# A change to a kernel

A Trainium2 kernel in raw Bass. Each change is traced through the code before it is run; then its result is given, and at the end why.

## The inputs

From the reference program:

~~~python
kernel_name = 'mk_perceiver_d2_seqx_r4_3369b1'
~~~

The reference program's inputs, by name, type and shape:

~~~text
x: float32 [2, 256, 256]
ctx_768: float32 [2, 4096, 192]
L0_xattn_Wq: float32 [256, 1024]
L0_xattn_Wk: float32 [192, 1024]
L0_xattn_Wv: float32 [192, 1024]
L0_xattn_Wo: float32 [1024, 256]
L0_xattn_bo: float32 [256]
L0_xattn_q_down: float32 [256, 32]
L0_xattn_q_up: float32 [32, 1024]
L0_xattn_q_alpha: float32 [1]
L0_xattn_k_down: float32 [192, 32]
L0_xattn_k_up: float32 [32, 1024]
L0_xattn_k_alpha: float32 [1]
L0_xattn_v_down: float32 [192, 32]
L0_xattn_v_up: float32 [32, 1024]
L0_xattn_v_alpha: float32 [1]
L0_xattn_o_down: float32 [1024, 32]
L0_xattn_o_up: float32 [32, 256]
L0_xattn_o_alpha: float32 [1]
L0_xattn_Wk_ipa: float32 [192, 1024]
L0_xattn_Wv_ipa: float32 [192, 1024]
L0_attn_W_in: float32 [1288, 256]
L0_attn_b_in: float32 [1288]
L0_attn_conv_w: float32 [768, 4]
L0_attn_conv_b: float32 [768]
L0_attn_dt_bias: float32 [8]
L0_attn_A_log: float32 [8]
L0_attn_D: float32 [8]
L0_attn_norm_w: float32 [512]
L0_attn_W_out: float32 [256, 512]
L0_attn_b_out: float32 [256]
L0_ffn_gate_w: float32 [8, 256]
L0_ffn_w_gate: float32 [8, 128, 256]
L0_ffn_w_up: float32 [8, 128, 256]
L0_ffn_w_down: float32 [8, 256, 128]
L1_xattn_Wq: float32 [256, 256]
L1_xattn_bq: float32 [256]
L1_xattn_Wk: float32 [192, 256]
L1_xattn_bk: float32 [256]
L1_xattn_Wv: float32 [192, 256]
L1_xattn_bv: float32 [256]
L1_xattn_Wo: float32 [256, 256]
L1_xattn_bo: float32 [256]
L1_xattn_ln_gamma: float32 [256]
L1_xattn_ln_beta: float32 [256]
L1_attn_w_q: float32 [256, 256]
L1_attn_w_k: float32 [256, 256]
L1_attn_w_v: float32 [256, 256]
L1_attn_w_o: float32 [256, 256]
L1_ffn_gate_w: float32 [8, 256]
L1_ffn_beta: float32 [8]
L1_ffn_gate_proj_w: float32 [8, 256, 512]
L1_ffn_up_proj_w: float32 [8, 256, 512]
L1_ffn_down_proj_w: float32 [8, 512, 256]
L1_ffn_shared_gate_w: float32 [1, 256, 512]
L1_ffn_shared_up_w: float32 [1, 256, 512]
L1_ffn_shared_down_w: float32 [1, 512, 256]
~~~

## The kernel

This version passes the check below. Parts that the changes do not touch are left out, as marked.

~~~python
from contextlib import ExitStack
import numpy as np
import concourse.bass as bass
from concourse import mybir
from concourse.alu_op_type import AluOpType as ALU
F32 = mybir.dt.float32
F32R = mybir.dt.float32r
U32 = mybir.dt.uint32
ACT = mybir.ActivationFunctionType
AX = mybir.AxisListType.X
P = 128
B = 2
L = 256
D = 256
T = B * L
TT = T // P
DC = D // P
CD = 192
CB = CD - P
N = 4096
KT = N // P
# ... lines 22 to 29 left out
        self.ones = self.sbuf(ctx, "ones", [P, P])
        self.psum = ctx.enter_context(nc.psum_tensor("psum_banks", [P, 8, BANK], F32))
        self.context_parts = nc.dram_tensor("ctx_parts", (B, 3, P, N), F32, kind="Internal").ap()
    def sbuf(self, ctx, name, shape, dtype=F32, side=None):
        return ctx.enter_context(self.nc.sbuf_tensor(self.unused(name), shape, dtype, side=side or "left"))
    def sem(self, ctx, name, lasting=False):
        semaphore = (self.program if lasting else ctx).enter_context(self.nc.semaphore(self.unused(name)))
        if not lasting:
            assert semaphore.num not in self.counted, "a semaphore that hasn't been cleared since its last use"
            self.counted.add(semaphore.num)
        return semaphore
# ... lines 41 to 46 left out
            def _(pool):
                for first, last in zip(firsts, lasts):
                    pool.sem_clear(range(first, last + 1))
# ... lines 50 to 62 left out
            def _(sp):
                sp.dma_start(core.x[:, :, :],
                             core.args["x"].rearrange("b (t p) d -> p (b t) d", p=P)).then_inc(x_in, 16)
                start_large(sp)
                sp.wait_ge(x_in, 16)
            @block.scalar
            def _(act):
                start_small(act)
            @block.gpsimd
            def _(pool):
                pool.memset(core.ident[:, :], 0.0).then_inc(zeroed, 1)
                pool.memset(core.ones[:, :], 1.0)
                pool.wait_ge(zeroed, 1)
                pool.affine_select(out=core.ident[:, :], in_=core.ident[:, :], compare_op=ALU.not_equal, fill=1.0,
                                   base=0, pattern=[[-1, P]], channel_multiplier=1)
def layernorm_transposed(core, xnT, tag, meanwhile=None, rows=None):
    nc, psum = core.nc, core.psum
# ... lines 80 to 94 left out
            def _(sp):
                if meanwhile:
                    meanwhile(sp)
# ... lines 98 to 114 left out
            def _(act):
                act.wait_ge(has_moments, TT + 1)
                act.activation(std[:, :], moments[:, :, 1], ACT.Sqrt, bias=eps[:, :]).then_inc(has_std, 1)
                act.wait_ge(transposed, TT)
                act.activation(xnT[:, 0, :], psum[:, 0, :], ACT.Copy)
# ... lines 120 to 130 left out
QUADS = H0 // 4
RANK = 32
IPA = 4
SCALE0 = HD0 ** -0.5
CHUNK = 512
CHUNKS = N // CHUNK
STEPS = KT // 2
# ... lines 138 to 170 left out
    nc, psum = core.nc, core.psum
# ... lines 172 to 185 left out
            def _(sp):
                for i, w in enumerate((wk, wv)):
                    sp.wait_ge(lo_ready, 2 * i + 2)
                    sp.dma_start(w_parts[i], w[:, :, :].bitcast(F32)).then_inc(parts_stored, 16)
# ... lines 190 to 228 left out
            def _(act):
                for j, n in enumerate("kv"):
                    out = wk if n == "k" else wv
                    for c in range(2):
                        act.wait_ge(summed, 4 * j + 2 * c + 2)
                        act.activation(out[:, 2 * c, :], raw[n][:, c, :], ACT.Copy).then_inc(hi_ready, 1)
def l0_queries(core, wq, xnT, qT, last, tokens):
    nc, psum = core.nc, core.psum
# ... lines 237 to 241 left out
            def _(sp):
                for dst, src in last.pairs:
                    sp.dma_start(dst, src).then_inc(last.arrived, 16)
                for step in range(tokens.SLOTS):
                    tokens.start(sp, step)
# ... lines 247 to 256 left out
            def _(dve):
                for j in range(PAIRS):
                    dve.wait_ge(q_done, j + 1)
                    dve.tensor_copy(qT[:, j, :], psum[:, j % 4, :]).then_inc(q_kept, 1)
# ... lines 261 to 271 left out
        at = quad % QUADS * QW0
        sp.dma_start(self.wv_q[:, :, :].bitcast(F32), self.w_parts[1, :, :, at:at + QW0]).then_inc(self.wv_in, 16)
def own_half(chunk, parity):
    rows = slice(CB, P) if parity == 0 else slice(0, CB)
# ... lines 276 to 285 left out
    s.arrived = core.sem(ctx, "ipa_in")
    return s
def l0_last_weights_and_context(core, last, qT, p_ipaT, parts_stored, first_w, tokens, started, cA_hi, cA_lo, cB):
    nc, psum = core.nc, core.psum
    HK = H0 * IPA
    G, SLOTS, STEPS_C = tokens.G, tokens.SLOTS, tokens.STEPS
# ... lines 292 to 305 left out
        k_done = core.sem(ctx, "k_ipa_done")
        k_ready = core.sem(ctx, "k_ipa_ready")
        sT_done = core.sem(ctx, "sT_ipa_done")
        sT_kept = core.sem(ctx, "sT_ipa_kept")
        s_done = core.sem(ctx, "s_ipa_done")
# ... lines 311 to 330 left out
            def _(pool):
                pool.memset(k_block[:, :, :, :], 0.0).then_inc(consts, 1)
# ... lines 333 to 467 left out
class ContextLoads:
    G = 4
    SLOTS = 4
    STEPS = KT // G
    def __init__(self, core, ctx, b):
        self.core, self.b = core, b
        self.tok = core.sbuf(ctx, f"ctx_tok_b{b}", [P, self.SLOTS, self.G, 2 * P])
        self.arrived = [core.sem(ctx, f"ctx_arrived{i}_b{b}") for i in range(self.SLOTS)]
    def start(self, sp, step):
        rows = slice(step * self.G * P, (step + 1) * self.G * P)
        slot = step % self.SLOTS
# ... lines 479 to 524 left out
def l0_attention(core, keep, late, first_w, cA_hi, cA_lo, cB, qT, p_ipaT):
    nc, psum = core.nc, core.psum
    QW = 4 * HD0
# ... lines 528 to 530 left out
    SLOTS = 4
# ... lines 532 to 543 left out
        keys = core.sbuf(ctx, "keys", [P, 2, 2, N], F32R)
        values = core.sbuf(ctx, "values", [P, KT, QW])
# ... lines 546 to 552 left out
        probs = core.sbuf(ctx, "probs", [P, SLOTS, 2, 2, L])
        sums = core.sbuf(ctx, "sums", [P, 2, 2, L])
        raw = core.sbuf(ctx, "raw_out", [P, 2, L])
        sem = lambda n: core.sem(ctx, n)
# ... lines 557 to 559 left out
        k_done, v_done = sem("k_done"), sem("v_done")
        k_hi = sem("k_hi")
        k_lo = sem("k_lo")
        v_kept = sem("v_kept")
# ... lines 564 to 572 left out
        s_done = sem("scores_done")
        p_ready = sem("probs_ready")
        pv_done = sem("pv_done")
# ... lines 576 to 1097 left out
        cA_hi = core.sbuf(late, "cA_hi", [P, N], F32R, side="right")
        cA_lo = core.sbuf(late, "cA_lo", [P, N], F32R, side="right")
        cB = core.sbuf(late, "cB", [P, N], F32R, side="right")
# ... lines 1101 to 1117 left out
XT = DIN // P
CT = XT + 2
# ... lines 1120 to 1124 left out
    nc, psum = core.nc, core.psum
    with ExitStack() as ctx:
        turned = core.sem(ctx, tag + "_w_turned")
        kept = [core.sem(ctx, f"{tag}_w_kept{i}") for i in range(2)]
# ... lines 1129 to 1139 left out
            def _(act):
                for i, (src, dst) in enumerate(items):
                    if i % 2 == 0:
                        rows, cols = src.shape
                        act.wait_ge(turned, i + 1)
                        act.activation(dst, psum[0:cols, i % 8, 0:rows], ACT.Copy).then_inc(kept[0], 1)
            @block.vector
            def _(dve):
                for i, (src, dst) in enumerate(items):
                    if i % 2 == 1:
                        rows, cols = src.shape
                        dve.wait_ge(turned, i + 1)
                        dve.tensor_copy(dst, psum[0:cols, i % 8, 0:rows]).then_inc(kept[1], 1)
# ... lines 1153 to 1155 left out
    arrived = [core.sem(ctx, f"{tag}_arrived{i}", lasting=True) for i in range(2)]
# ... lines 1157 to 1162 left out
        def _(sp):
            start(sp, 0)
        @block.scalar
        def _(act):
            start(act, 1)
# ... lines 1168 to 1171 left out
        def _(sp):
            for semaphore, count in loads:
                sp.wait_ge(semaphore, count)
# ... lines 1175 to 1177 left out
    nc, psum = core.nc, core.psum
# ... lines 1179 to 1197 left out
            def _(pool):
                pool.memset(xpad[:, :, :, 0:TAPS - 1], 0.0).then_inc(padded, 1)
# ... lines 1200 to 1263 left out
    nc, psum = core.nc, core.psum
# ... lines 1265 to 1348 left out
            def _(act):
                for u in range(UNITS):
                    act.wait_ge(gap_ready, 2 * u + 2)
                    if u >= 2:
                        act.wait_ge(mix_ready, u - 1)
                    act.activation(decay[:, u % 2, :], gap[:, u % 2, :], ACT.Exp).then_inc(decay_ready, 1)
# ... lines 1355 to 1381 left out
    nc, psum = core.nc, core.psum
    with ExitStack() as ctx:
        sq = core.sbuf(ctx, "y_squared", [P, XT, T])
# ... lines 1385 to 1388 left out
        squared = core.sem(ctx, "y_squared_ready")
# ... lines 1390 to 1397 left out
            def _(pool):
                pool.memset(eps[:, :], SSM_EPS).then_inc(biased, 1)
                for c in range(1, XT, 2):
                    pool.tensor_tensor(s.y[:, c, :], s.y[:, c, :], s.z[:, c, :], ALU.mult).then_inc(gated, 1)
                pool.tensor_tensor(core.x[:, :, :], core.x[:, :, :], s.b_out[:, None, :].to_broadcast([P, TT, D]),
                                   ALU.add).then_inc(biased, 1)
# ... lines 1404 to 1458 left out
    s.arrived = core.sem(ctx, "ssm_arrived", lasting=True)
# ... lines 1460 to 1501 left out
    s.bias = core.sbuf(ctx, tag + "_beta", [P, EX])
    s.arrived = core.sem(ctx, tag + "_gate_in")
# ... lines 1504 to 1510 left out
def route(core, xnT, w, beta, top, weight, tag, sort=None):
    nc, psum = core.nc, core.psum
    with ExitStack() as ctx:
        gate, bias, gate_in, loads = w.gate, w.bias, w.arrived, w.loads
# ... lines 1515 to 1519 left out
        index = core.sbuf(ctx, tag + "_index", [P, TT, 8], U32)
# ... lines 1521 to 1536 left out
            def _(pool):
                pool.iota(number[:, :], pattern=[[1, EX]], base=0, channel_multiplier=0,
                          allow_small_or_imprecise_dtypes=True).then_inc(numbered, 1)
                if sort is not None:
                    sort_constants(pool, sort, numbered)
# ... lines 1542 to 1555 left out
            def _(act):
                act.wait_ge(logit_ready, 1)
                act.activation(e[:, :, :], logit[:, :, :], ACT.Exp, scale=-1.0).then_inc(exp_ready, 1)
# ... lines 1559 to 1616 left out
    s.arrived = core.sem(ctx, "l1w_first_arrived", lasting=True)
# ... lines 1618 to 1625 left out
    nc, psum, a = core.nc, core.psum, core.args
# ... lines 1627 to 1655 left out
                def _(sp):
                    for dst, src in w_l1.pairs:
                        sp.dma_start(dst, src).then_inc(w_l1.arrived, 16)
# ... lines 1659 to 1696 left out
                def _(act):
                    for e in range(EX):
                        act.wait_ge(gate_done, e + 1)
                        if e >= 2:
                            act.wait_ge(hidden_ready, e - 1)
                        act.activation(act_gate[:, e % 2, :], psum[:, 2, :], ACT.Silu).then_inc(silu_ready, 1)
# ... lines 1703 to 1726 left out
MT = M1 // P
# ... lines 1728 to 1731 left out
RAW_SLOTS = 3
# ... lines 1733 to 1744 left out
    s.arrived = [core.sem(ctx, f"moe1_w_arrived{i}", lasting=True) for i in range(RAW_SLOTS)]
# ... lines 1746 to 1759 left out
    s.before = core.sbuf(ctx, "tokens_before", [P, P])
# ... lines 1761 to 1768 left out
    s.slot = core.sbuf(ctx, "choice_slot", [P, CHOICES], U32)
# ... lines 1770 to 1784 left out
def l1_mixture(core, s):
    nc, psum, a = core.nc, core.psum, core.args
    with ExitStack() as ctx:
# ... lines 1788 to 1793 left out
        w_gu, wd, arrived = s.w_gu, s.wd, s.arrived
# ... lines 1795 to 1809 left out
        sem = lambda n: core.sem(ctx, "moe1_" + n)
# ... lines 1811 to 1823 left out
        routed, _ = routed_weights(core)
# ... lines 1825 to 1840 left out
        with nc.Block() as block:
# ... lines 1842 to 2090 left out
            def _(pool):
                def split_down(lot):
                    slot, raw = lot % 2, lot % RAW_SLOTS
# ... lines 2094 to 2110 left out
H1, HD1 = 16, 16
GROUP = 4
GROUPS = H1 // GROUP
GD = GROUP * HD1
VW = HD1 + 1
HEAD_PAIRS = H1 // 2
SCALE1 = HD1 ** -0.5
NORM_EPS = 1e-12
def l1x_queries(core, s, first):
    nc, psum = core.nc, core.psum
    with ExitStack() as ctx:
# ... lines 2122 to 2124 left out
        sq = core.sbuf(ctx, "q1_squared", [P, TT, D])
        ss = core.sbuf(ctx, "q1_sum_squares", [P, TT])
        norm = core.sbuf(ctx, "q1_norm", [P, TT])
# ... lines 2128 to 2132 left out
        squared = core.sem(ctx, "q1_ss_ready")
# ... lines 2134 to 2141 left out
            def _(sp):
                for c in range(C_SLOTS):
                    load_context_parts(sp, core, 0, s.c, c)
                sp.wait_ge(s.arrived, 16 * len(s.pairs))
# ... lines 2146 to 2160 left out
            def _(pool):
                pool.memset(qn[:, :, :, 3, :], 0.0).then_inc(padded, 1)
# ... lines 2163 to 2197 left out
def l1x_weights(core, s, first):
    nc = core.nc
    with ExitStack() as ctx:
        raw = first.raw
        hi = core.sem(ctx, "wkv1_hi")
        with nc.Block() as block:
            @block.sync
            def _(sp):
                with nc.allow_non_contiguous_dma(reason="vectors of a few hundred elements as columns"):
                    for dst, src in s.pairs:
                        sp.dma_start(dst, src).then_inc(s.arrived, 16)
            @block.scalar
            def _(act):
                act.wait_ge(first.arrived, 16 * len(first.pairs))
                for c in range(2):
                    act.activation(s.wkv[:, 2 * c, :], raw[:, c, :, :].rearrange("p k n -> p (k n)"),
                                   ACT.Copy).then_inc(hi, 1)
            @block.vector
            def _(dve):
                for c in range(2):
                    dve.wait_ge(hi, c + 1)
                    dve.tensor_tensor(s.wkv[:, 2 * c + 1, :], raw[:, c, :, :].rearrange("p k n -> p (k n)"),
                                      s.wkv[:, 2 * c, :].bitcast(F32), ALU.subtract)
C_SLOTS = 3
C_PARTS_AT = 210912
def context_part_buffers(core, ctx):
    c = Tiles()
    c.parts = core.nc.alloc_sbuf_tensor_at(core.unused("c1_parts"), [P, 3, C_SLOTS, CHUNK], F32R, offset=C_PARTS_AT)
    c.arrived = [[core.sem(ctx, f"c1_arrived{i}_b{b}") for i in range(C_SLOTS)] for b in range(B)]
    return c
def load_context_parts(sp, core, b, c, n):
# ... lines 2229 to 2240 stand in the diff
        sem = lambda n: core.sem(ctx, n)
        k_done = sem("k1_done")
        k_hi = sem("k1_hi")
        k_lo = sem("k1_lo")
        squared = sem("k1_squared_ready")
        v_done = sem("v1_done")
        v_kept = sem("v1_kept")
        n_done = sem("k1_norms_done")
        n_read = sem("k1_norms_read")
        n_step = sem("k1_norm_step")
        pairs_padded = sem("k_pairs_padded")
        sq_summed = sem("k1_squares_summed")
# ... lines 2253 to 2284 stand in the diff
                                             start=n == 0, stop=n == len(passes) - 1)
                        last.then_inc(k_done, 1)
                def project_values(c, slot):
                    for half in range(2):
                        pe.wait_ge(v_kept, c * 2 + half + 1)
                        for j in range(2):
                            g = 2 * half + j
                            for n, (part, operand) in enumerate(passes):
                                last = pe.matmul(psum[:, 4 + half, j * D:(j + 1) * D], operand[:, slot, g * P:(g + 1) * P],
                                                 s.wkv[:, part, D:2 * D], start=n == 0, stop=n == len(passes) - 1)
                        last.then_inc(v_done, 1)
                def sum_squares(c):
                    pe.wait_ge(sq_summed, c + 1)
                    pe.wait_ge(n_read, c + 1)
# ... lines 2299 to 2301 left out
                    last.then_inc(n_done, 1)
                pe.sem_inc(n_done, 1)
                for c in range(CHUNKS):
                    project_keys(c, c % SLOTS)
                    if c >= 1:
                        sum_squares(c - 1)
                    project_values(c, c % SLOTS)
                sum_squares(CHUNKS - 1)
            @block.scalar
# ... lines 2311 to 2324 stand in the diff
                        keys_hi(c, d)
                    for d in range(2):
                        squares(c, d)
                act.wait_ge(n_read, CHUNKS + 2)
# ... lines 2329 to 2354 stand in the diff
                for c in range(CHUNKS):
                    for d in range(2):
# ... lines 2357 to 2382 stand in the diff
        sem = lambda n: core.sem(ctx, n)
        s_done = sem("scores1_done")
        p_ready = sem("probs1_ready")
        pv_done = sem("pv1_done")
        kept = sem("o1_kept")
# ... lines 2388 to 2405 stand in the diff
                    kt = step % KT
                    act.wait_ge(s_done, step + 1)
                    if step >= PROB_SLOTS:
                        act.wait_ge(pv_done, step - PROB_SLOTS + 1)
                    bank = 2 + 2 * (step % 3)
                    act.activation(probs[:, step % PROB_SLOTS, :, :], psum[:, bank:bank + 2, :].rearrange("p t (a q) -> p (t a) q", q=L),
                                   ACT.Exp, scale=inv_norm[:, kt:kt + 1]).then_inc(p_ready, 1)
# ... lines 2413 to 2442 stand in the diff
                    if step + 2 < STEPS1:
                        scores(step + 2)
                    weigh(step)
def l1x_output(core, s, w_self, w_mixture):
    nc, psum = core.nc, core.psum
    with ExitStack() as ctx:
        inv = core.sbuf(ctx, "o1_inv", [P, TT, H1])
        o = core.sbuf(ctx, "o1", [P, TT, D])
# ... lines 2451 to 2457 left out
        sem = lambda n: core.sem(ctx, n)
# ... lines 2459 to 2461 left out
        with nc.Block() as block:
            @block.sync
            def _(sp):
                for dst, src in w_self.pairs:
                    sp.dma_start(dst, src).then_inc(w_self.arrived, 16)
                _, shared = routed_weights(core)
                fetch_expert(w_mixture, sp, 0, shared, 0)
                clear_slots(w_mixture, sp)
            @block.gpsimd
            def _(pool):
                pool.memset(w_mixture.zeros[:, :], 0.0).then_inc(w_mixture.zeros_ready, 1)
                pool.memset(eps[:, :], LN_EPS).then_inc(qp_biased, 1)
                pool.tensor_tensor(s.Qp[:, :, :], s.Qp[:, :, :], s.bo[:, None, :].to_broadcast([P, TT, D]),
                                   ALU.add).then_inc(qp_biased, 1)
# ... lines 2476 to 2529 left out
            def _(act):
                act.wait_ge(chain, 3 * TT)
                act.wait_ge(qp_biased, 1)
                act.activation(std[:, :], moments[:, :, 1], ACT.Sqrt, bias=eps[:, :]).then_inc(std_ready, 1)
def l1_cross_attention(core, ctx, first):
    s = Tiles()
    s.Qp = core.sbuf(ctx, "Qp", [P, TT, D])
    s.q_parts = core.sbuf(ctx, "q1_parts_turned", [P, HEAD_PAIRS, T], F32R)
    s.wkv = core.sbuf(ctx, "wkv1", [P, SPLITS, 2 * D], F32R)
    s.bk = core.sbuf(ctx, "bk1", [P, DC])
    s.bv = core.sbuf(ctx, "bv1", [P, D])
# ... lines 2541 to 2543 left out
    s.wo = core.sbuf(ctx, "wo1", [P, DC, D])
    s.o_raw = core.sbuf(ctx, "o_raw1", [P, GROUPS, T])
    a = core.args
    s.arrived = core.sem(ctx, "l1w_arrived", lasting=True)
    s.pairs = [(s.bk[:, :], columns(a["L1_xattn_bk"])),
               (s.bv[:, :], broadcast_rows(a["L1_xattn_bv"], P)),
               (s.bo[:, :], broadcast_rows(a["L1_xattn_bo"], P)),
               (s.gamma[:, :], broadcast_rows(a["L1_xattn_ln_gamma"], P)),
# ... lines 2552 to 2570 stand in the diff
def l1_self_attention_weights(core, ctx):
    a, s = core.args, Tiles()
    s.cos = core.sbuf(ctx, "rope_cos_t", [P, 2, HD1])
    s.sin = core.sbuf(ctx, "rope_sin_t", [P, 2, HD1])
    s.raw = core.sbuf(ctx, "self_raw", [P, 4, DC, D])
    s.arrived = core.sem(ctx, "self_w_arrived", lasting=True)
    s.pairs = [(s.raw[:, i, :, :], a[f"L1_attn_w_{n}"].rearrange("(c p) n -> p c n", p=P)) for i, n in enumerate("qkvo")]
    s.pairs += [(s.cos[:, :, :], a["rope_cos"].rearrange("(t p) d -> p t d", p=P)),
                (s.sin[:, :, :], a["rope_sin"].rearrange("(t p) d -> p t d", p=P))]
    s.loads = [(s.arrived, 16 * len(s.pairs))]
    return s
def l1_self_attention(core, s):
    nc, psum = core.nc, core.psum
    with ExitStack() as ctx:
# ... lines 2585 to 2599 left out
        with ExitStack() as mid:
# ... lines 2601 to 2603 left out
            parts = core.sbuf(mid, "qk_self_parts", [P, TT, 2, H1, 4, HD1])
            sem = lambda n: core.sem(mid, n)
            qk_done, v_done, rotated, summed, v_kept = (sem(n) for n in ("qk_done", "vself_done", "qk_rotated_step", "qk_summed", "v_self_kept"))
            hi_ready, hi_spread, lo_ready, padded = (sem(n) for n in ("qk_self_hi_ready", "qk_self_hi_spread", "qk_self_lo_ready", "qk_self_padded"))
            turned, kept = sem("qk_self_turned"), [sem("qk_self_kept_act"), sem("qk_self_kept_dve")]
# ... lines 2609 to 2614 left out
            with nc.Block() as block:
# ... lines 2616 to 2675 left out
                def _(dve):
# ... lines 2677 to 2688 left out
                    def split(t):
                        whole = qk[:, t, :].rearrange("p (h d) -> p h d", d=HD1)
# ... lines 2691 to 2706 left out
        QT = L // P
# ... lines 2708 to 2711 left out
        probs = core.sbuf(ctx, "self_probs", [P, 4, GROUP, L])
        neg_max = core.sbuf(ctx, "self_neg_max", [P, TT, HEAD_PAIRS, 2])
        neg_turned = core.sbuf(ctx, "self_neg_max_turned", [H1, T], F32R)
        o_raw = core.sbuf(ctx, "self_o_raw", [P, GROUPS, T])
# ... lines 2716 to 2718 left out
        sem = lambda n: core.sem(ctx, n)
        s_done, max_ready, neg_ready, p_ready, pv_done, kept, inv_ready, o_ready, back, o_turned, oT_ready, y_done = (
# ... lines 2721 to 2724 left out
        SLOTS = 3
        def bank_of(i):
            return 2 + 2 * (i % SLOTS)
        with nc.Block() as block:
# ... lines 2729 to 2737 left out
            def _(pe):
                def scores(i):
                    item, bank = items[i], bank_of(i)
                    if i >= SLOTS:
                        other = items[i - SLOTS]
# ... lines 2743 to 2749 left out
                    else:
                        kind, b, x, y = item
                        g, at = (y, x) if kind == "top" else (x, y)
                        if kind == "exp":
                            pe.wait_ge(neg_in[b], 16 * HEAD_PAIRS)
                        tile, whole = slice(b * L + at * P, b * L + (at + 1) * P), slice(b * L, (b + 1) * L)
# ... lines 2756 to 2847 left out
        stored = core.sem(ctx, "stored")
        with nc.Block() as block:
            @block.sync
            def _(sp):
                sp.dma_start(out.rearrange("b (t p) d -> p (b t) d", p=P), core.x[:, :, :]).then_inc(stored, 16)
                sp.wait_ge(stored, 16)
def perceiver(nc, args, out):
    with ExitStack() as ctx:
        core = Core(nc, ctx, args)
# ... lines 2857 to 2882 left out
    for name, value in {**inputs, "rope_cos": cos, "rope_sin": sin}.items():
        value = np.ascontiguousarray(value)
# ... lines 2885 to 2890 left out
~~~

## The check

Each version is built for the chip and then run in the instruction-level simulator with its race detector on. The run must end, and the outputs must be finite and agree with the reference within bounds. A version can fail by a data race, a semaphore race, a deadlock, NaN or inf, wrong values, a read of memory that it has not written, or a refusal by the build. The simulator fills memory that was never written with NaN and refuses most reads of bytes that still belong to an earlier tile.

## Change 1, to the kernel above

~~~diff
--- before.py
+++ after.py
@@ -2229,12 +2229,25 @@
     for i in range(3):
         sp.dma_start(c.parts[:, i, n % C_SLOTS, :].bitcast(F32),
                      core.context_parts[b, i, :, n * CHUNK:(n + 1) * CHUNK]).then_inc(c.arrived[b][n % C_SLOTS], 16)
-def l1x_keys_values(core, b, s, keys, values, inv_norm, k_ready):
+K_SLOTS = 2
+def keep_values_half(dve, core, s, b, c, half, bank, v_done, v_kept):
+    dve.wait_ge(v_done, c * 2 + half + 1)
+    for j in range(2):
+        last = dve.tensor_tensor(
+            s.values[b][:, :, bass.ds(c * 4 + 2 * half + j, 1), :, 0:HD1].rearrange("p g a h d -> p (g a) h d"),
+            core.psum[:, bank, j * D:(j + 1) * D].rearrange("p (g h d) -> p g h d", h=GROUP, d=HD1),
+            s.bv[:, :].rearrange("p (g h d) -> p g h d", h=GROUP, d=HD1), ALU.add)
+    last.then_inc(v_kept, 1)
+def store_keys(sp, s, b, c, stored):
+    sp.dma_start(s.k_parts[b, :, :, :, c * CHUNK:(c + 1) * CHUNK].rearrange("a d p n -> p a d n"),
+                 s.k_staged[:, c % K_SLOTS, :, :, :].bitcast(F32)).then_inc(stored, 16)
+def l1x_keys_values(core, s, inv_norm, k_ready, stored):
     nc, psum = core.nc, core.psum
     G = 4
     SLOTS = C_SLOTS
+    staged = s.k_staged
     cA_hi, cA_lo, cB = (s.c.parts[:, i, :, :] for i in range(3))
-    arrived = s.c.arrived[b]
+    arrived = s.c.arrived[0]
     with ExitStack() as ctx:
         sq = core.sbuf(ctx, "k1_squared", [P, 2, CHUNK])
         norm = core.sbuf(ctx, "k1_norm", [P, KT])
@@ -2253,32 +2266,33 @@
         with nc.Block() as block:
             @block.gpsimd
             def _(pool):
-                pool.memset(values[:, :, :, :, HD1], 1.0)
-                pool.memset(s.values_flat[:, GROUPS * KT * GROUP * VW:], 0.0)
-                if b == 0:
-                    for half in range(2):
-                        pool.memset(s.k_pairs[:, half, :, :].bitcast(F32), 0.0).then_inc(pairs_padded, 1)
+                for b in range(B):
+                    pool.memset(s.values[b][:, :, :, :, HD1], 1.0)
+                    pool.memset(s.values_flat[b][:, GROUPS * KT * GROUP * VW:], 0.0)
+                for half in range(2):
+                    pool.memset(s.k_pairs[:, half, :, :].bitcast(F32), 0.0).then_inc(pairs_padded, 1)
                 for c in range(CHUNKS):
                     pool.wait_ge(squared, c * 2 + 4)
                     pool.tensor_tensor(sq[:, 0, :], sq[:, 0, :], sq[:, 1, :], ALU.add).then_inc(sq_summed, 1)
             @block.sync
             def _(sp):
-                for c in range(SLOTS, CHUNKS):
-                    sp.wait_ge(v_done, 2 * (c - SLOTS + 1))
-                    load_context_parts(sp, core, b, s.c, c)
-                    if c == CHUNKS // 2 + 2:
-                        if b == 0:
-                            sp.wait_ge(pairs_padded, 2)
-                        sp.wait_ge(k_hi, CHUNKS * 2)
-                        sp.wait_ge(k_lo, CHUNKS * 2 + 4)
-                        load_key_pairs(sp, s, keys, 0, 0, k_ready)
+                for c in range(CHUNKS):
+                    sp.wait_ge(k_lo, 2 * c + 4)
+                    store_keys(sp, s, 0, c, stored)
+                    if c + SLOTS < CHUNKS:
+                        sp.wait_ge(v_done, 2 * (c + 1))
+                        load_context_parts(sp, core, 0, s.c, c + SLOTS)
+                    if c == CHUNKS // 2:
+                        sp.wait_ge(pairs_padded, 2)
+                        sp.wait_ge(stored, CHUNKS // 2 * 16)
+                        load_key_pairs(sp, s, 0, 0, 0, k_ready)
             @block.tensor
             def _(pe):
                 passes = ((0, cA_hi), (1, cA_hi), (0, cA_lo), (2, cB), (3, cB))
                 def project_keys(c, slot):
                     pe.wait_ge(arrived[slot], (c // SLOTS + 1) * 48)
                     for d in range(2):
-                        pe.wait_ge(k_lo, c * 4 + 2 * d + 2)
+                        pe.wait_ge(k_lo, c * 2 + d + 1)
                         pe.wait_ge(squared, c * 2 + d + 1)
                         for n, (part, operand) in enumerate(passes):
                             last = pe.matmul(psum[:, 2 + d, :], s.wkv[:, part, d * P:(d + 1) * P], operand[:, slot, :],
@@ -2311,14 +2325,14 @@
             def _(act):
                 act.sem_inc(squared, 2)
                 def keys_hi(c, d):
+                    if c >= K_SLOTS:
+                        act.wait_ge(stored, (c - K_SLOTS + 1) * 16)
                     act.wait_ge(k_done, c * 2 + d + 1)
-                    for half in range(2):
-                        rows = slice(GD * half, GD * (half + 1))
-                        act.activation(keys[rows, 2 * d + half, bass.ds(c * CHUNK, CHUNK)], psum[rows, 2 + d, :],
-                                       ACT.Identity, bias=s.bk[rows, d:d + 1]).then_inc(k_hi, 1)
+                    act.activation(staged[:, c % K_SLOTS, 0, d, :], psum[:, 2 + d, :], ACT.Identity,
+                                   bias=s.bk[:, d:d + 1]).then_inc(k_hi, 1)
                 def squares(c, d):
                     act.wait_ge(n_done, c + 1)
-                    act.wait_ge(k_lo, c * 4 + 2 * d + 6)
+                    act.wait_ge(k_lo, c * 2 + d + 3)
                     act.activation(sq[:, d, :], psum[:, 2 + d, :], ACT.Square, bias=s.bk[:, d:d + 1]).then_inc(squared, 1)
                 for c in range(CHUNKS):
                     for d in range(2):
@@ -2329,26 +2343,14 @@
                 act.activation(norm[:, :], inv_norm[:, :], ACT.Sqrt).then_inc(n_step, 1)
             @block.vector
             def _(dve):
-                dve.sem_inc(k_lo, 4)
+                dve.sem_inc(k_lo, 2)
                 dve.sem_inc(v_kept, 2)
                 dve.sem_inc(n_read, 2)
                 def keys_lo(c, d):
-                    for half in range(2):
-                        rows, other = slice(GD * half, GD * (half + 1)), slice(GD * (1 - half), GD * (2 - half))
-                        dve.wait_ge(k_hi, c * 4 + 2 * d + half + 1)
-                        cols = bass.ds(c * CHUNK, CHUNK)
-                        dve.scalar_tensor_tensor(keys[other, 2 * d + half, cols], psum[rows, 2 + d, :],
-                                                 s.bk[rows, d:d + 1], keys[rows, 2 * d + half, cols].bitcast(F32),
-                                                 ALU.add, ALU.subtract).then_inc(k_lo, 1)
-                def keep_values(c):
-                    for half in range(2):
-                        dve.wait_ge(v_done, c * 2 + half + 1)
-                        for j in range(2):
-                            last = dve.tensor_tensor(
-                                values[:, :, bass.ds(c * G + 2 * half + j, 1), :, 0:HD1].rearrange("p g a h d -> p (g a) h d"),
-                                psum[:, 4 + half, j * D:(j + 1) * D].rearrange("p (g h d) -> p g h d", h=GROUP, d=HD1),
-                                s.bv[:, :].rearrange("p (g h d) -> p g h d", h=GROUP, d=HD1), ALU.add)
-                        last.then_inc(v_kept, 1)
+                    dve.wait_ge(k_hi, c * 2 + d + 1)
+                    dve.scalar_tensor_tensor(staged[:, c % K_SLOTS, 1, d, :], psum[:, 2 + d, :], s.bk[:, d:d + 1],
+                                             staged[:, c % K_SLOTS, 0, d, :].bitcast(F32), ALU.add,
+                                             ALU.subtract).then_inc(k_lo, 1)
                 def keep_norms(c):
                     dve.wait_ge(n_done, c + 2)
                     dve.tensor_copy(inv_norm[:, bass.ds(c * G, G)], psum[:, 6 + c % 2, 0:G]).then_inc(n_read, 1)
@@ -2357,26 +2359,238 @@
                         keys_lo(c, d)
                     if c >= 1:
                         keep_norms(c - 1)
-                    keep_values(c)
+                    for half in range(2):
+                        keep_values_half(dve, core, s, 0, c, half, 4 + half, v_done, v_kept)
                 keep_norms(CHUNKS - 1)
                 dve.wait_ge(n_step, 1)
                 dve.tensor_scalar(norm[:, :], norm[:, :], NORM_EPS, None, ALU.max).then_inc(n_step, 1)
                 dve.wait_ge(n_step, 2)
                 dve.reciprocal(inv_norm[:, :], norm[:, :])
 HT = KT // 2
-PAIR_COPIES = 3 * GROUP
-def load_key_pairs(sp, s, keys, g, half, k_ready):
+PAIR_COPIES = 2 * 3
+HALVES = 2 * GROUPS
+STEPS1 = GROUPS * KT
+def load_key_pairs(sp, s, b, g, half, k_ready):
     cols = slice(half * HT * P, (half + 1) * HT * P)
+    for r in range(2):
+        for i, part in enumerate((0, 1, 0)):
+            to = GD * r + HD1 * i
+            rows = s.k_parts[b, part, g // 2, GD * (g % 2):GD * (g % 2 + 1), cols]
+            sp.dma_start(s.k_pairs[to:to + HD1, half, :, :].bitcast(F32),
+                         rows.rearrange("(t r w) n -> r w t n", r=2, w=HD1)[r, :, :, :]).then_inc(k_ready[half], 16)
+def score_products(pe, core, s, b, step, bank):
+    g, kt = step // KT, step % KT
+    half, at = kt // HT, kt % HT * P
+    for pair in range(2):
+        for h in range(2):
+            rows = slice(GD * h, GD * (h + 1))
+            last = pe.matmul(core.psum[:, bank + h, pair * L:(pair + 1) * L], s.k_pairs[rows, half, pair, at:at + P],
+                             s.q_parts[rows, 2 * g + pair, b * L:(b + 1) * L], start=True, stop=True)
+    return last
+def weigh_products(pe, core, s, b, step, probs):
+    g, kt = step // KT, step % KT
     for r in range(GROUP):
-        hi, lo = GD * (g % 2) + HD1 * r, GD * (1 - g % 2) + HD1 * r
-        for i, row in enumerate((hi, lo, hi)):
-            to = GD * (r % 2) + HD1 * i
-            sp.dma_start(s.k_pairs[to:to + HD1, half, r // 2, :].bitcast(F32),
-                         keys[row:row + HD1, g, cols].bitcast(F32)).then_inc(k_ready[half], 16)
-def l1x_attention(core, b, s, keys, inv_norm, k_ready):
+        at = ((g * KT + kt) * GROUP + r) * VW
+        last = pe.matmul(core.psum[32 * r:32 * r + 32, g % 2, 0:L], s.values_flat[b][:, at:at + 32],
+                         probs[:, r % 2 * 2 + r // 2, :], start=kt == 0, stop=kt == KT - 1, tile_position=(0, 32 * r))
+    return last
+KV_FROM, KV_TO = 6, 123
+KEY_PASSES = 5
+KV_TILES = ("key0", "key1", "norm", "value0", "value1")
+PIECES_OF_TILE = {"key0": 5, "key1": 5, "norm": 4, "value0": 10, "value1": 10}
+PIECE_COST = {"key0": 18, "key1": 18, "norm": 18, "value0": 10, "value1": 10}
+def next_row_pieces():
+    pieces = []
+    for c in range(CHUNKS + 1):
+        for kind in KV_TILES:
+            if (kind == "norm" and c >= 1) or (kind != "norm" and c < CHUNKS):
+                pieces += [(kind, c - (kind == "norm"), n) for n in range(PIECES_OF_TILE[kind])]
+    whole = sum(PIECE_COST[kind] for kind, c, n in pieces)
+    of_step = {step: [] for step in range(STEPS1)}
+    spent = 0
+    for piece in pieces:
+        of_step[KV_FROM + spent * (KV_TO - KV_FROM) // whole].append(piece)
+        spent += PIECE_COST[piece[0]]
+    return of_step
+def kv_bank(kind, c):
+    return 6 + (5 * (c + (kind == "norm")) + KV_TILES.index(kind)) % 2
+def l1x_attention_and_next_keys(core, s, inv_norm, k_ready, stored):
     nc, psum = core.nc, core.psum
-    HALVES = 2 * GROUPS
-    STEPS1 = GROUPS * KT
+    G = 4
+    SLOTS = C_SLOTS
+    staged = s.k_staged
+    cA_hi, cA_lo, cB = (s.c.parts[:, i, :, :] for i in range(3))
+    arrived = s.c.arrived[1]
+    pieces = next_row_pieces()
+    last_step = {(kind, c): step for step in pieces for kind, c, n in pieces[step]}
+    with ExitStack() as ctx:
+        PROB_SLOTS = 3
+        probs = core.sbuf(ctx, "probs1", [P, PROB_SLOTS, GROUP, L])
+        sq = core.sbuf(ctx, "k1_squared", [P, 2, 2, CHUNK])
+        norm = core.sbuf(ctx, "k1_norm", [P, KT])
+        sem = lambda n: core.sem(ctx, n)
+        s_done = sem("scores1_done")
+        p_ready = sem("probs1_ready")
+        pv_done = sem("pv1_done")
+        kept = sem("o1_kept")
+        k_done = sem("next_k1_done")
+        k_hi = sem("next_k1_hi")
+        k_lo = sem("next_k1_lo")
+        squared = sem("next_k1_squared_ready")
+        sq_summed = sem("next_k1_squares_summed")
+        v_done = sem("next_v1_done")
+        v_kept = sem("next_v1_kept")
+        n_done = sem("next_k1_norms_done")
+        n_read = sem("next_k1_norms_read")
+        n_step = sem("next_k1_norm_step")
+        with nc.Block() as block:
+            @block.sync
+            def _(sp):
+                for c in range(SLOTS):
+                    load_context_parts(sp, core, 1, s.c, c)
+                sp.wait_ge(stored[0], CHUNKS * 16)
+                load_key_pairs(sp, s, 0, 0, 1, k_ready[0])
+                for n in range(HALVES):
+                    sp.wait_ge(k_lo, 2 * n + 2)
+                    store_keys(sp, s, 1, n, stored[1])
+                    if n + SLOTS < CHUNKS:
+                        sp.wait_ge(v_done, 2 * n + 2)
+                        load_context_parts(sp, core, 1, s.c, n + SLOTS)
+                    sp.wait_ge(pv_done, (n + 1) * HT)
+                    if n + 2 < HALVES:
+                        load_key_pairs(sp, s, 0, (n + 2) // 2, n % 2, k_ready[0])
+                    else:
+                        sp.wait_ge(stored[1], CHUNKS // 2 * (n % 2 + 1) * 16)
+                        load_key_pairs(sp, s, 1, 0, n % 2, k_ready[1])
+            @block.gpsimd
+            def _(pool):
+                for c in range(CHUNKS):
+                    pool.wait_ge(squared, c * 2 + 2)
+                    pool.tensor_tensor(sq[:, c % 2, 0, :], sq[:, c % 2, 0, :], sq[:, c % 2, 1, :],
+                                       ALU.add).then_inc(sq_summed, 1)
+            @block.vector
+            def _(dve):
+                def keep_keys(c, d):
+                    kept_hi, kept_lo = (staged[:, c % K_SLOTS, part, d, :] for part in range(2))
+                    bank = kv_bank(f"key{d}", c)
+                    if c >= K_SLOTS:
+                        dve.wait_ge(stored[1], (c - K_SLOTS + 1) * 16)
+                    dve.wait_ge(k_done, c * 2 + d + 1)
+                    dve.tensor_scalar(kept_hi, psum[:, bank, :], s.bk[:, d:d + 1], None, ALU.add).then_inc(k_hi, 1)
+                    dve.wait_ge(k_hi, c * 2 + d + 1)
+                    dve.scalar_tensor_tensor(kept_lo, psum[:, bank, :], s.bk[:, d:d + 1], kept_hi.bitcast(F32), ALU.add,
+                                             ALU.subtract).then_inc(k_lo, 1)
+                def keep_norms(c):
+                    dve.wait_ge(n_done, c + 1)
+                    dve.tensor_copy(inv_norm[1][:, bass.ds(c * G, G)], psum[:, kv_bank("norm", c), 0:G]).then_inc(n_read, 1)
+                def keep_output(g):
+                    dve.wait_ge(pv_done, (g + 1) * KT)
+                    dve.tensor_copy(s.o_raw[:, g, 0:L], psum[:, g % 2, 0:L]).then_inc(kept, 1)
+                for c in range(CHUNKS):
+                    for d in range(2):
+                        keep_keys(c, d)
+                    if c >= 1:
+                        keep_norms(c - 1)
+                    for half in range(2):
+                        keep_values_half(dve, core, s, 1, c, half, kv_bank(f"value{half}", c), v_done, v_kept)
+                    if c % 2 == 1 and c < CHUNKS - 1:
+                        keep_output(c // 2)
+                keep_norms(CHUNKS - 1)
+                dve.wait_ge(n_step, 1)
+                dve.tensor_scalar(norm[:, :], norm[:, :], NORM_EPS, None, ALU.max).then_inc(n_step, 1)
+                dve.wait_ge(n_step, 2)
+                dve.reciprocal(inv_norm[1][:, :], norm[:, :])
+                keep_output(GROUPS - 1)
+            @block.scalar
+            def _(act):
+                def weights(step):
+                    act.wait_ge(s_done, step + 1)
+                    if step >= PROB_SLOTS:
+                        act.wait_ge(pv_done, step - PROB_SLOTS + 1)
+                    bank = 2 + 2 * (step % 2)
+                    act.activation(probs[:, step % PROB_SLOTS, :, :], psum[:, bank:bank + 2, :].rearrange("p t (a q) -> p (t a) q", q=L),
+                                   ACT.Exp, scale=inv_norm[0][:, step % KT:step % KT + 1]).then_inc(p_ready, 1)
+                def squares(c, d):
+                    if c >= 2:
+                        act.wait_ge(n_done, c - 1)
+                    act.wait_ge(k_done, c * 2 + d + 1)
+                    act.activation(sq[:, c % 2, d, :], psum[:, kv_bank(f"key{d}", c), :], ACT.Square,
+                                   bias=s.bk[:, d:d + 1]).then_inc(squared, 1)
+                for step in range(STEPS1):
+                    weights(step)
+                    for c in range(CHUNKS):
+                        for d in range(2):
+                            if step == last_step[f"key{d}", c] + 2:
+                                squares(c, d)
+                act.wait_ge(n_read, CHUNKS)
+                act.activation(norm[:, :], inv_norm[1][:, :], ACT.Sqrt).then_inc(n_step, 1)
+            @block.tensor
+            def _(pe):
+                passes = ((0, cA_hi), (1, cA_hi), (0, cA_lo), (2, cB), (3, cB))
+                def scores(step):
+                    if step % KT % HT == 0:
+                        pe.wait_ge(k_ready[0][step % KT // HT], (step // KT + 1) * PAIR_COPIES * 16)
+                    if step >= 2:
+                        pe.wait_ge(p_ready, step - 1)
+                    score_products(pe, core, s, 0, step, 2 + 2 * (step % 2)).then_inc(s_done, 1)
+                def weigh(step):
+                    pe.wait_ge(p_ready, step + 1)
+                    if step % KT == 0 and step >= 2 * KT:
+                        pe.wait_ge(kept, step // KT - 1)
+                    weigh_products(pe, core, s, 0, step, probs[:, step % PROB_SLOTS, :, :]).then_inc(pv_done, 1)
+                def project_keys(c, d, n):
+                    part, operand = passes[n]
+                    if n == 0 and d == 0:
+                        pe.wait_ge(arrived[c % SLOTS], (c // SLOTS + 1) * 48)
+                    if n == 0 and c >= 1:
+                        pe.wait_ge(v_kept, 2 * c - 1 + d)
+                    out = pe.matmul(psum[:, kv_bank(f"key{d}", c), :], s.wkv[:, part, d * P:(d + 1) * P],
+                                    operand[:, c % SLOTS, :], start=n == 0, stop=n == KEY_PASSES - 1)
+                    if n == KEY_PASSES - 1:
+                        out.then_inc(k_done, 1)
+                def sum_squares(c, n):
+                    if n == 0:
+                        pe.wait_ge(sq_summed, c + 1)
+                        if c < CHUNKS - 1:
+                            pe.wait_ge(k_lo, 2 * c + 3)
+                            pe.wait_ge(squared, 2 * c + 3)
+                        else:
+                            pe.wait_ge(v_kept, 2 * c + 1)
+                    out = pe.matmul(psum[:, kv_bank("norm", c), n:n + 1], sq[:, c % 2, 0, n * P:(n + 1) * P],
+                                    core.ones[:, 0:1], start=True, stop=True)
+                    if n == G - 1:
+                        out.then_inc(n_done, 1)
+                def project_values(c, half, n):
+                    j, (part, operand) = n // KEY_PASSES, passes[n % KEY_PASSES]
+                    g = 2 * half + j
+                    if n == 0 and (half == 0 or c == 0):
+                        pe.wait_ge(k_lo, 2 * c + 2 - half)
+                        pe.wait_ge(squared, 2 * c + 2 - half)
+                    elif n == 0:
+                        pe.wait_ge(n_read, c)
+                    out = pe.matmul(psum[:, kv_bank(f"value{half}", c), j * D:(j + 1) * D],
+                                    operand[:, c % SLOTS, g * P:(g + 1) * P], s.wkv[:, part, D:2 * D],
+                                    start=n % KEY_PASSES == 0, stop=n % KEY_PASSES == KEY_PASSES - 1)
+                    if n == 2 * KEY_PASSES - 1:
+                        out.then_inc(v_done, 1)
+                def project(piece):
+                    kind, c, n = piece
+                    if kind in ("key0", "key1"):
+                        project_keys(c, int(kind == "key1"), n)
+                    if kind == "norm":
+                        sum_squares(c, n)
+                    if kind in ("value0", "value1"):
+                        project_values(c, int(kind == "value1"), n)
+                scores(0)
+                scores(1)
+                for step in range(STEPS1):
+                    if step + 2 < STEPS1:
+                        scores(step + 2)
+                    weigh(step)
+                    for piece in pieces[step]:
+                        project(piece)
+def l1x_attention(core, s, inv_norm, k_ready):
+    nc, psum = core.nc, core.psum
     with ExitStack() as ctx:
         PROB_SLOTS = 3
         probs = core.sbuf(ctx, "probs1", [P, PROB_SLOTS, GROUP, L])
@@ -2388,18 +2602,14 @@
         with nc.Block() as block:
             @block.sync
             def _(sp):
-                for n in range(1, HALVES):
-                    if n >= 2:
-                        sp.wait_ge(pv_done, (n - 1) * HT)
-                    load_key_pairs(sp, s, keys, n // 2, n % 2, k_ready)
-                    if n == 1 and b + 1 < B:
-                        for c in range(C_SLOTS):
-                            load_context_parts(sp, core, b + 1, s.c, c)
+                for n in range(2, HALVES):
+                    sp.wait_ge(pv_done, (n - 1) * HT)
+                    load_key_pairs(sp, s, 1, n // 2, n % 2, k_ready)
             @block.vector
             def _(dve):
                 for g in range(GROUPS):
                     dve.wait_ge(pv_done, (g + 1) * KT)
-                    dve.tensor_copy(s.o_raw[:, g, b * L:(b + 1) * L], psum[:, g % 2, 0:L]).then_inc(kept, 1)
+                    dve.tensor_copy(s.o_raw[:, g, L:2 * L], psum[:, g % 2, 0:L]).then_inc(kept, 1)
             @block.scalar
             def _(act):
                 for step in range(STEPS1):
@@ -2413,30 +2623,16 @@
             @block.tensor
             def _(pe):
                 def scores(step):
-                    g, kt = step // KT, step % KT
-                    half, at = kt // HT, kt % HT * P
-                    if kt % HT == 0:
-                        pe.wait_ge(k_ready[half], (g + 1) * PAIR_COPIES * 16)
+                    if step % KT % HT == 0:
+                        pe.wait_ge(k_ready[step % KT // HT], (step // KT + 1) * PAIR_COPIES * 16)
                     if step >= 3:
                         pe.wait_ge(p_ready, step - 2)
-                    for pair in range(2):
-                        for h in range(2):
-                            rows = slice(GD * h, GD * (h + 1))
-                            last = pe.matmul(psum[:, 2 + 2 * (step % 3) + h, pair * L:(pair + 1) * L],
-                                             s.k_pairs[rows, half, pair, at:at + P],
-                                             s.q_parts[rows, 2 * g + pair, b * L:(b + 1) * L], start=True, stop=True)
-                    last.then_inc(s_done, 1)
+                    score_products(pe, core, s, 1, step, 2 + 2 * (step % 3)).then_inc(s_done, 1)
                 def weigh(step):
-                    g, kt = step // KT, step % KT
                     pe.wait_ge(p_ready, step + 1)
-                    if kt == 0 and g >= 2:
-                        pe.wait_ge(kept, g - 1)
-                    for r in range(GROUP):
-                        at = ((g * KT + kt) * GROUP + r) * VW
-                        last = pe.matmul(psum[32 * r:32 * r + 32, g % 2, 0:L], s.values_flat[:, at:at + 32],
-                                         probs[:, step % PROB_SLOTS, r % 2 * 2 + r // 2, :], start=kt == 0, stop=kt == KT - 1,
-                                         tile_position=(0, 32 * r))
-                    last.then_inc(pv_done, 1)
+                    if step % KT == 0 and step >= 2 * KT:
+                        pe.wait_ge(kept, step // KT - 1)
+                    weigh_products(pe, core, s, 1, step, probs[:, step % PROB_SLOTS, :, :]).then_inc(pv_done, 1)
                 scores(0)
                 scores(1)
                 for step in range(STEPS1):
@@ -2552,19 +2748,21 @@
                (s.beta[:, :], broadcast_rows(a["L1_xattn_ln_beta"], P)),
                (s.wo[:, :, :], a["L1_xattn_Wo"].rearrange("(c p) n -> p c n", p=P))]
     s.c = context_part_buffers(core, ctx)
+    s.k_parts = core.nc.dram_tensor("k1_parts", (B, 2, DC, P, N), F32, kind="Internal").ap()
     l1x_weights(core, s, first)
     l1x_queries(core, s, first)
     with ExitStack() as big:
-        keys = core.sbuf(big, "keys1", [P, GROUPS, N], F32R)
-        s.values_flat = core.sbuf(big, "values1", [P, GROUPS * KT * GROUP * VW + 16])
-        values = s.values_flat[:, 0:GROUPS * KT * GROUP * VW].rearrange("p (g k h d) -> p g k h d", g=GROUPS, k=KT, h=GROUP)
-        inv_norm = core.sbuf(big, "k1_inv_norm", [P, KT])
+        s.k_staged = core.sbuf(big, "keys1_staged", [P, K_SLOTS, 2, DC, CHUNK], F32R)
+        s.values_flat = [core.sbuf(big, f"values1_b{b}", [P, GROUPS * KT * GROUP * VW + 16]) for b in range(B)]
+        s.values = [flat[:, 0:GROUPS * KT * GROUP * VW].rearrange("p (g k h d) -> p g k h d", g=GROUPS, k=KT, h=GROUP)
+                    for flat in s.values_flat]
+        inv_norm = [core.sbuf(big, f"k1_inv_norm_b{b}", [P, KT]) for b in range(B)]
         s.k_pairs = core.sbuf(big, "k_pairs", [P, 2, 2, N // 2], F32R)
-        for b in range(B):
-            with ExitStack() as each:
-                k_ready = [core.sem(each, f"k_pairs_ready{half}_b{b}") for half in range(2)]
-                l1x_keys_values(core, b, s, keys, values, inv_norm, k_ready)
-                l1x_attention(core, b, s, keys, inv_norm, k_ready)
+        k_ready = [[core.sem(big, f"k_pairs_ready{half}_b{b}") for half in range(2)] for b in range(B)]
+        stored = [core.sem(big, f"k_parts_stored_b{b}") for b in range(B)]
+        l1x_keys_values(core, s, inv_norm[0], k_ready[0], stored[0])
+        l1x_attention_and_next_keys(core, s, inv_norm, k_ready, stored)
+        l1x_attention(core, s, inv_norm[1], k_ready[1])
     later = l1_self_attention_weights(core, ctx), l1_mixture_weights(core, ctx)
     l1x_output(core, s, *later)
     return later
~~~

### Trace

1. The hunks, in order.
- Helpers `keep_values_half` and `store_keys` are new. Keys now go through `s.k_staged` (2 slots) to a DRAM tensor `k_parts`, counted by `stored`.
- `l1x_keys_values` now serves b=0 only. `k_lo` counts 2 per chunk instead of 4, and the memsets cover both value buffers.
- `load_key_pairs` reads `k_parts` with 6 copies. `score_products` and `weigh_products` are factored out.
- `next_row_pieces` and `kv_bank` schedule the b=1 projections into steps 6 to 122, on banks 6 and 7.
- The new phase `l1x_attention_and_next_keys` runs b=0 attention on banks 0 to 5 alongside the b=1 keys and values.
- `l1x_attention` serves b=1 only. The allocations under `big` are rearranged.

2. Space. The old `big` holds 65536 + 34880 + 128 + 32768 = 133312 bytes per partition. The new one holds 16384 + 69760 + 256 + 32768 = 119168. The new middle phase adds 12288 + 8192 + 128, giving 139776. The old attention phase reached 133312 + 12288 = 145600. The peak falls, so space is no concern.

3. Counts in phase 1. After `dve.sem_inc(k_lo, 2)`, `keys_lo(c, d)` brings `k_lo` to 2c+d+3.
- `project_keys` waits 2c+d+1, which is chunk c-1 in the same bank.
- `squares` waits 2c+d+3, its own low part.
- The store waits 2c+4, both halves.
- For c=0 the values are 1 and 2, then 3 and 4, then 4. For c=7 they are 15 and 16, then 17 and 18, then 18. These agree.

4. Do the key pairs keep their layout? `"(t r w) n -> r w t n"` splits 64 rows as t=2, r=2, w=16, so head 2t+r goes to pair t, row block r. The old code put head r at pair `r // 2`, block `r % 2`. The part order (0, 1, 0) matches hi, lo, hi. Six copies per load give 96, which matches `PAIR_COPIES * 16`. Rows 48 to 63 of each block stay zero from the memset, and `pairs_padded` 2 is awaited before the first load.

5. Does `stored` prove which store ended? SP issues store c once `k_lo` reaches 2c+4. Slot 1 needs nothing from store 0, so stores 0 and 1 can be in flight together. `keys_hi(2, 0)` then waits `stored` at 16 and overwrites slot 0. The Trainium skill, on DMA bandwidth and descriptors, says each of up to 16 engines posts its own increment and that two DMAs in flight on one semaphore can fill the count early. Store 1's increments may therefore stand in for part of store 0's. The same holds at c=4: stores 0 to 4 are issued, the wait is for 64, and `load_key_pairs` then reads chunks 0 to 3 from DRAM. This is an open hazard, and the context loads avoid it with one semaphore per slot.

6. The phase boundary. The last `stored` wait on ACT is `keys_hi(7, ...)` at 96, so stores 6 and 7 of b=0 are unawaited. In the next phase only SP waits `stored[0]` at 128. DVE's `keep_keys(0, 0)` skips its wait because c < K_SLOTS, and needs only `k_done` 1. PE reaches that piece at step 6, behind `arrived[0]` at 48. SP issues those context loads before its wait on `stored[0]`, and `k_ready[0][1]` is first needed at `scores(16)`, issued in step 14. No wait on `stored` orders store 6's read of slot 0 before DVE's write, but the context loads behind it on the SP queue, awaited at `arrived[0]`, do. What the block exit does is not printed.

7. Middle-phase schedule. The cost is 380 for c=0, 452 for each of c=1 to 7, and 72 for the last norm, 3616 in all. Chunk 2 starts at 832, step 32; chunk 4 at 1736, step 62; chunk 6 at 2640, step 91. DVE's `keep_output(0)` needs `pv_done` 32, which exists by then. `keep_output(1)` needs 64, and PE first waits for later DVE work at the norm piece in step 67. `keep_output(2)` needs 96, and the matching norm piece is in step 97. These close without a cycle.

8. SP in that phase. At n=0 it needs `k_lo` 2, `v_done` 2 and `pv_done` 16, then loads the pairs for step 32, which PE asks for in step 30. At n=5 it loads the pairs for step 112, asked for in step 110; chunk 5's keys are done in the eighties. At n=7 it waits `pv_done` 128 and `stored[1]` 128, both reachable. No deadlock appears.

9. Reuse of banks 6 and 7. For c=0 the banks are key0 6, key1 7, value0 7, value1 6. For c=1 they are key0 7, key1 6, norm 7, value0 6, value1 7. `value0` at c=0 waits `k_lo` 2 and `squared` 2, so key1 has been read. `key0` at c=1 waits `v_kept` 1. The norm of chunk 0 waits `k_lo` 3 and `squared` 3. `value1` at c=1 waits `n_read` 1. The last norm takes bank 6 and waits `v_kept` 15. PE never writes over an unread tile.

10. Are the two readers of a key bank kept apart? In phase 1, ACT's `squares` has `act.wait_ge(k_lo, c * 2 + d + 3)`, so DVE has finished with the bank. In the middle phase `squares` has only `n_done` (for c >= 2) and `act.wait_ge(k_done, c * 2 + d + 1)`. DVE's `keep_keys` waits on the same `k_done` and reads `psum[:, bank, :]` twice. For c=0, d=0 both read bank 6 on all partitions.

11. Does anything indirect order them? ACT runs `squares` after `weights(last_step + 2)`. That needs `s_done` for scores which PE issued before the key's last piece, plus `pv_done`. Neither depends on `k_lo` or any later DVE work. DVE may be delayed by a `stored[1]` wait or by `keep_output` and still be reading then. The Trainium skill's PSUM page counts a ScalarE read against a VectorE read of one bank and quadrant as a collision. No printed line closes this.

12. Other operands. The `sq` slots are guarded by `n_done` c-1. `kept_hi` is read after `k_hi`. The DVE instructions have one PSUM tensor input each, which is legal. `inv_norm[1]` is complete at `n_read` 8 before the Sqrt.

13. Weighing. Arithmetic, space and progress look sound. Two orderings are missing: the shared `stored` count, and two engines reading one key bank. The first could be named a semaphore race, but its effect is also an unordered overwrite of a staged slot. The other is a plain unordered access. A pass would need a checker that treats one queue's DMAs as ordered and ignores paired reads. The forecast is a data race.

Verdict before the run: it fails with a data race (chance of passing: 30 in 100).

### Result

The version failed with a semaphore race.

~~~text
SemaphoreRace: Activation (I-15863) waits for semaphore $134 k_parts_stored_b0 >= 16, which can be met by SP (I-15449) (incremented it to 16) and also by SP (I-15455) (incremented it to 32): on hardware the wait may pass after either.
~~~

## Trying a fix

Step 5 found this. Activation I-15863 is the `>= 16` wait of `keys_hi(2, 0)`; SP I-15449 is likely store 0 (to 16), I-15455 store 1 (to 32). Each slot needs its own count, for both rows. Step 10's unordered access is mended too, and a wait is added for step 6's.

~~~diff
--- before.py
+++ after.py
@@ -2241,5 +2241,5 @@
 def store_keys(sp, s, b, c, stored):
     sp.dma_start(s.k_parts[b, :, :, :, c * CHUNK:(c + 1) * CHUNK].rearrange("a d p n -> p a d n"),
-                 s.k_staged[:, c % K_SLOTS, :, :, :].bitcast(F32)).then_inc(stored, 16)
+                 s.k_staged[:, c % K_SLOTS, :, :, :].bitcast(F32)).then_inc(stored[c % K_SLOTS], 16)
 def l1x_keys_values(core, s, inv_norm, k_ready, stored):
     nc, psum = core.nc, core.psum
@@ -2285,5 +2285,6 @@
                     if c == CHUNKS // 2:
                         sp.wait_ge(pairs_padded, 2)
-                        sp.wait_ge(stored, CHUNKS // 2 * 16)
+                        for slot_stored in stored:
+                            sp.wait_ge(slot_stored, CHUNKS // 2 // K_SLOTS * 16)
                         load_key_pairs(sp, s, 0, 0, 0, k_ready)
             @block.tensor
@@ -2327,5 +2328,5 @@
                 def keys_hi(c, d):
                     if c >= K_SLOTS:
-                        act.wait_ge(stored, (c - K_SLOTS + 1) * 16)
+                        act.wait_ge(stored[c % K_SLOTS], c // K_SLOTS * 16)
                     act.wait_ge(k_done, c * 2 + d + 1)
                     act.activation(staged[:, c % K_SLOTS, 0, d, :], psum[:, 2 + d, :], ACT.Identity,
@@ -2449,5 +2450,6 @@
                 for c in range(SLOTS):
                     load_context_parts(sp, core, 1, s.c, c)
-                sp.wait_ge(stored[0], CHUNKS * 16)
+                for slot_stored in stored[0]:
+                    sp.wait_ge(slot_stored, CHUNKS // K_SLOTS * 16)
                 load_key_pairs(sp, s, 0, 0, 1, k_ready[0])
                 for n in range(HALVES):
@@ -2461,5 +2463,6 @@
                         load_key_pairs(sp, s, 0, (n + 2) // 2, n % 2, k_ready[0])
                     else:
-                        sp.wait_ge(stored[1], CHUNKS // 2 * (n % 2 + 1) * 16)
+                        for slot_stored in stored[1]:
+                            sp.wait_ge(slot_stored, CHUNKS // 2 // K_SLOTS * (n % 2 + 1) * 16)
                         load_key_pairs(sp, s, 1, 0, n % 2, k_ready[1])
             @block.gpsimd
@@ -2475,5 +2478,7 @@
                     bank = kv_bank(f"key{d}", c)
                     if c >= K_SLOTS:
-                        dve.wait_ge(stored[1], (c - K_SLOTS + 1) * 16)
+                        dve.wait_ge(stored[1][c % K_SLOTS], c // K_SLOTS * 16)
+                    else:
+                        dve.wait_ge(stored[0][c % K_SLOTS], CHUNKS // K_SLOTS * 16)
                     dve.wait_ge(k_done, c * 2 + d + 1)
                     dve.tensor_scalar(kept_hi, psum[:, bank, :], s.bk[:, d:d + 1], None, ALU.add).then_inc(k_hi, 1)
@@ -2515,4 +2520,5 @@
                         act.wait_ge(n_done, c - 1)
                     act.wait_ge(k_done, c * 2 + d + 1)
+                    act.wait_ge(k_lo, c * 2 + d + 1)
                     act.activation(sq[:, c % 2, d, :], psum[:, kv_bank(f"key{d}", c), :], ACT.Square,
                                    bias=s.bk[:, d:d + 1]).then_inc(squared, 1)
@@ -2760,5 +2766,5 @@
         s.k_pairs = core.sbuf(big, "k_pairs", [P, 2, 2, N // 2], F32R)
         k_ready = [[core.sem(big, f"k_pairs_ready{half}_b{b}") for half in range(2)] for b in range(B)]
-        stored = [core.sem(big, f"k_parts_stored_b{b}") for b in range(B)]
+        stored = [[core.sem(big, f"k_parts_stored{i}_b{b}") for i in range(K_SLOTS)] for b in range(B)]
         l1x_keys_values(core, s, inv_norm[0], k_ready[0], stored[0])
         l1x_attention_and_next_keys(core, s, inv_norm, k_ready, stored)
~~~

Store c+2 follows the wait for store c, so no slot has two counted stores in flight. Half a row is 32 per slot, a whole row 64. Two semaphores are added. The new `k_lo` wait in `squares` could deadlock, but its tightest case, chunk 6 at step 95, needs `pv_done` 96, which `weights(95)` already permits. Semaphore clearing in left-out lines and faults hidden behind the first message remain risks; a pass is likelier than not. Chance of passing: 77 in 100.

The patched version passed the check.

The run confirms that one count per staging slot ends the reported race, and that the added `k_lo` wait does not deadlock; it was not run on a chip. The patch cures the fault and keeps the change. It gives up the overlap of ACT's square with DVE's reads of one key bank. That wait was not tested alone, so the runs do not show whether the check needs it. The printed lines show no other place to mend.

## Why change 1 failed

Rule, from the message: a wait must not be satisfiable by different increments. At this wait, where each store adds 16, an increment that it does not count is safe only when it is ordered after the wait, or after the increments that the wait counted; store 1's is ordered after neither. The skill page on DMA says why it matters: the increments of two DMAs in flight on one semaphore add up.

Before the change no key was staged or stored. Each row's keys stayed in the `keys` buffer, and SP waited for `k_hi` and `k_lo` before copying from it, so no key write waited on a count of stores.

A chip could be harmed, by that page: 128 partitions spread over 16 engines, each posting its own increment, so a count of 16 could mix both stores while store 0 still reads slot 0. ACT would overwrite unsent keys.

The trace in hindsight. Step 5 reached the cause. Step 13 misranked it: "The first could be named a semaphore race, but its effect is also an unordered overwrite". The check lists semaphore races separately, and a wait met by different increments is exactly that. This wait, at chunk 2 of the first phase, also comes before both other suspects, which lie in the next phase.

Step 10's suspect, ScalarE and VectorE reading one key bank together, was not reported. The patched version removes it: `squares` waits `act.wait_ge(k_lo, c * 2 + d + 1)`, after DVE's last read. Whether it would have been flagged was not run.

Step 6's pair of accesses was not reported either. The patched version adds an `else` branch in which `keep_keys` waits for its own slot's stores of the first row. The context loads, awaited at `arrived[0]`, already ordered these accesses, so that wait is more than was needed. The step 7 figures recount correctly.

To carry over. When a change stages data through several slots with DMAs counted on one semaphore, check each wait for an increment that it does not count and that is ordered neither after the wait nor after the increments it counted. If there is one, forecast a semaphore race at the earliest such wait, whatever memory overwrite follows from it. A DMA issued before the wait is harmless if it was itself held back until the counted ones had ended, as store 4 is at SP's wait for 32 in the patched version.
